# A change to a kernel

A Trainium2 kernel in raw Bass. Each change is traced through the code before it is run; then its result is given, and at the end why.

## The inputs

The reference program's inputs, by name, type and shape:

~~~text
L0_attn_encodings: float32 [1, 4096, 256]
L0_attn_attn_W: float32 [256, 768]
L0_attn_attn_b: float32 [768]
L0_attn_out_W: float32 [256, 256]
L0_attn_out_b: float32 [256]
L0_ffn_gate_w: float32 [256, 64]
L0_ffn_shared_gate_w: float32 [256, 1]
L0_ffn_shared_gate_up_w: float32 [256, 1024]
L0_ffn_shared_down_w: float32 [512, 256]
L0_ffn_expert_gate_up_w: float32 [64, 256, 256]
L0_ffn_expert_down_w: float32 [64, 128, 256]
L0_c: float32 [1, 256]
L0_wmod: float32 [256, 1536]
L1_attn_W_qkv: float32 [16, 256, 48]
L1_attn_W_out: float32 [16, 16, 256]
L1_ffn_gate_w: float32 [12, 256]
L1_ffn_expert_bias: float32 [12]
L1_ffn_w1: float32 [8, 512, 256]
L1_ffn_w2: float32 [8, 256, 512]
L1_c: float32 [1, 256]
L1_wmod: float32 [256, 1536]
~~~

## The kernel

This version passes the check below. Parts that the changes do not touch are left out, as marked.

~~~python
import concourse.bass as bass
import numpy as np
from concourse import mybir
from contextlib import ExitStack
F32 = mybir.dt.float32
BF16 = mybir.dt.bfloat16
I32 = mybir.dt.int32
U32 = mybir.dt.uint32
ALU = mybir.AluOpType
ACT = mybir.ActivationFunctionType
AX = mybir.AxisListType
P = 128
T = 4096
D = 256
KD = D // P
NT = T // P
CH = 512
NC = T // CH
TPC = CH // P
H = 16
HS = D // H
EPS = 1e-5
MASKED = -1e30
PARTS = 3
PAIRS = [(0, 0), (1, 0), (2, 0), (0, 1), (1, 1), (0, 2)]
SR = len(PAIRS) * HS
# ... lines 27 to 33 stand in the diff
IS = 512
ROW0 = D + E0
E1, EZ, F1 = 8, 4, 512
ET = E1 + EZ
class Env:
    pass
def new_sem(nc, e, name):
    e.sems.append(e.layer.enter_context(nc.semaphore(name)))
    return e.sems[-1]
def recycle_semaphores(nc, e):
    with nc.Block() as block:
        @block.sync
        def _(sp):
            for s in e.sems:
                sp.sem_clear(s)
    e.layer.close()
    e.sems = []
def settle(eng):
    eng.nop(nofuse=True)
def flat(ap):
    return ap.rearrange("p o d -> p (o d)")
def setup(nc, e, a):
    with ExitStack() as ctx:
        def sb(name, shape, dt=F32):
            return ctx.enter_context(nc.sbuf_tensor(name, shape, dt))
        def sem(name):
            return new_sem(nc, e, name)
# ... lines 61 to 68 left out
        rows = ctx.enter_context(nc.psum_tensor("rows", [P, 10, D], F32))
# ... lines 70 to 73 left out
        step = sem("setup_step")
        NS = 11
        with nc.Block() as block:
            @block.sync
            def _(sp):
# ... lines 79 to 91 left out
                for c in range(NC):
                    sp.dma_start(e.X[:, c * TPC:(c + 1) * TPC, :], xv[c]).then_inc(x_loaded, 16)
                sp.wait_ge(x_loaded, 16 * NC)
            @block.gpsimd
            def _(pool):
# ... lines 97 to 101 left out
                nc.gpsimd.memset(e.sum4[:, :], 0.0).then_inc(pool_step, 1)
# ... lines 103 to 109 left out
                for g in range(4):
                    pool.wait_ge(pool_step, 6 + g)
                    nc.gpsimd.affine_select(out=e.sum4[:, :], in_=e.sum4[:, :], compare_op=ALU.not_equal, fill=1.0,
                                            base=-VC * g, pattern=[[-1, VC]], channel_multiplier=1).then_inc(pool_step, 1)
                pool.wait_ge(const_made, 3)
                pool.wait_ge(pool_step, 10)
                nc.gpsimd.tensor_copy(e.ident_b[:, :], e.ident[:, :]).then_inc(const_made, 1)
# ... lines 117 to 121 left out
            def _(dve):
                n = [0]
                def link(ins):
                    n[0] += 1
                    ins.then_inc(step, 1)
                    dve.wait_ge(step, n[0])
                dve.wait_ge(silu_done, 1)
                dve.wait_ge(pool_step, 5)
                for l in range(2):
                    for k in range(KD):
                        nc.vector.tensor_scalar(c_rep[:, l, k, :], e.ones[:, :], c_silu[:, l, k:k + 1], None, ALU.mult).then_inc(rep_done, 1)
                dve.wait_ge(mod_done, 1)
                nc.vector.tensor_scalar(e.bias_qk[:, 0:KD], e.bias_qk[:, 0:KD], HS ** -0.5, None, ALU.mult)
# ... lines 135 to 139 left out
                nc.vector.tensor_copy(e.row_sb0[:, :], rows[:, 2, :])
                nc.vector.tensor_scalar(e.row_cb0[:, :], rows[:, 3, :], 1.0, None, ALU.add)
                nc.vector.tensor_copy(e.row_sb1[:, :], rows[:, 6, :])
                nc.vector.tensor_scalar(e.row_cb1[:, :], rows[:, 7, :], 1.0, None, ALU.add)
                for src, dst in ((0, e.row_ga0), (1, e.row_gb0), (4, e.row_ga1), (5, e.row_gb1)):
                    link(nc.vector.tensor_scalar(guard[:, 1, :], rows[:, src, :], 0.0, 2.0, ALU.is_ge, ALU.mult))
                    link(nc.vector.tensor_scalar(guard[:, 1, :], guard[:, 1, :], 1.0, None, ALU.subtract))
                    link(nc.vector.tensor_tensor(guard[:, 0, :], guard[:, 1, :], rows[:, src, :], ALU.mult))
                    link(nc.vector.tensor_scalar(guard[:, 0, :], guard[:, 0, :], 0.25, None, ALU.max))
                    link(nc.vector.tensor_tensor(dst[:, :], guard[:, 0, :], guard[:, 1, :], ALU.mult))
                link(nc.vector.tensor_tensor(e.row_ga1[:, :], e.row_ga1[:, :], rows[:, 8, :], ALU.mult))
                for k in range(KD):
                    nc.vector.tensor_tensor(e.w_out0[:, k, :], w_out0_raw[:, k, :], e.row_ga0[:, :], ALU.mult)
                link(nc.vector.tensor_tensor(e.b_out0[:, :], b_out0_raw[:, :], e.row_ga0[0:1, :], ALU.mult))
            @block.tensor
            def _(pe):
# ... lines 156 to 165 left out
                for j, (l, w) in enumerate(((0, 2), (0, 5), (0, 3), (0, 4), (1, 2), (1, 5), (1, 3), (1, 4))):
                    for k in range(KD):
                        nc.tensor.matmul(rows[:, j, :], c_rep[:, l, k, :], wmod[:, l, k, w * D:(w + 1) * D],
                                         start=(k == 0), stop=(k == KD - 1))
                for k in range(KD):
                    last = nc.tensor.matmul(rows[:, 8, :], e.ones[:, :], w_out1[:, k, :], start=(k == 0), stop=(k == KD - 1))
                last.then_inc(mod_done, 1)
def norm_stats(nc, e, dve, tag, step, stats_ready, root_done, src):
    n = 0
    for t in range(NT):
        nc.vector.bn_stats(e.bn6[:, t, :], src(t)).then_inc(step, 1)
    n += NT
    dve.wait_ge(step, n)
    for t in range(NT):
        nc.vector.bn_aggr(e.mv[:, t, :], e.bn6[:, t, :]).then_inc(step, 1)
    n += NT
    dve.wait_ge(step, n)
    nc.vector.tensor_scalar(e.var[:, :], e.mv[:, :, 1], EPS, None, ALU.add).then_inc(stats_ready, 1)
    dve.wait_ge(root_done, 1)
    nc.vector.reciprocal(e.rstd[:, :], e.root[:, :]).then_inc(step, 1)
    dve.wait_ge(step, n + 1)
    nc.vector.tensor_tensor(e.newt[:, :], e.rstd[:, :], e.rstd[:, :], ALU.mult).then_inc(step, 1)
    dve.wait_ge(step, n + 2)
    nc.vector.tensor_tensor(e.newt[:, :], e.newt[:, :], e.var[:, :], ALU.mult).then_inc(step, 1)
    dve.wait_ge(step, n + 3)
    nc.vector.tensor_scalar(e.newt[:, :], e.newt[:, :], -0.5, 1.5, ALU.mult, ALU.add).then_inc(step, 1)
    dve.wait_ge(step, n + 4)
    nc.vector.tensor_tensor(e.rstd[:, :], e.rstd[:, :], e.newt[:, :], ALU.mult).then_inc(step, 1)
    dve.wait_ge(step, n + 5)
    return n + 5
def project(nc, e, l, w_qkv, bias_v):
    with ExitStack() as ctx:
        def sb(name, shape, dt=F32):
            return ctx.enter_context(nc.sbuf_tensor(f"{name}{l}", shape, dt))
        def ps(name, shape):
            return ctx.enter_context(nc.psum_tensor(f"{name}{l}", shape, F32))
# ... lines 202 to 209 left out
        part = sb("part", [P, 2, PARTS, CH], BF16)
# ... lines 211 to 213 left out
        w_loaded, step, stats_ready, root_done = sem("w_loaded"), sem("step"), sem("stats"), sem("root")
# ... lines 215 to 221 left out
        with nc.Block() as block:
            @block.sync
            def _(sp):
                sp.dma_start(w[:, :, :, :], w_qkv.rearrange("(k p) s n -> p s k n", p=P)).then_inc(w_loaded, 16)
                if bias_v is not None:
                    sp.dma_start(bv[:, :], bias_v.to_broadcast([P, D])).then_inc(w_loaded, 16)
                def body(i):
                    for u in range(2):
                        for m in range(M):
# ... lines 231 to 235 left out
                            sp.dma_start(dst[:, g * P:(g + 1) * P, bass.ds(i * 2 * CH + u * CH, CH)].rearrange("s r t -> r s t"),
# ... lines 237 to 242 left out
            def _(dve):
                if bias_v is None:
                    nc.vector.memset(bv[:, :], 0.0).then_inc(step, 1)
                    dve.wait_ge(step, 1)
                norm_stats(nc, e, dve, l, sem("norm_step"), stats_ready, root_done, lambda t: e.X[:, t, :])
                if bias_v is not None:
                    dve.wait_ge(w_loaded, 32)
                def normalise(i, u):
                    for t in range(TPC):
                        tile = i * 2 * TPC + u * TPC + t
                        nc.vector.tensor_scalar(xn[:, u, t, :], flat(e.X[:, bass.ds(tile, 1), :]),
                                                e.mv[:, bass.ds(tile, 1), 0], e.rstd[:, bass.ds(tile, 1)],
                                                ALU.subtract, ALU.mult).then_inc(xn_ready, 1)
                def rests(i, u, m):
                    dve.wait_ge(first_ready, i * 2 * M + u * M + m + 1)
                    nc.vector.tensor_tensor(rest[:, m % 2, :], t32[:, m % 2, :], part[:, m % 2, 0, :], ALU.subtract).then_inc(rest_ready, 1)
                with dve.Fori(0, NC // 2, 1) as i:
                    for u in range(2):
                        normalise(i, u)
                        for m in range(M):
                            rests(i, u, m)
                        for q in range(TPC // 2):
                            dve.wait_ge(v_ready, i * 2 * 2 + u * 2 + q + 1)
                            for r in range(2):
                                tile = i * 2 * TPC + u * TPC + q * 2 + r
                                nc.vector.tensor_tensor(
                                    e.V[:, :, bass.ds(tile, 1), :].rearrange("p h o c -> p h (o c)"),
# ... lines 270 to 272 left out
            def _(act):
                act.wait_ge(stats_ready, 1)
                nc.scalar.activation(e.root[:, :], e.var[:, :], ACT.Sqrt).then_inc(root_done, 1)
                with act.Fori(0, NC // 2, 1) as i:
                    for u in range(2):
# ... lines 278 to 281 left out
                        for m in range(M):
                            n = i * 2 * M + u * M + m
                            act.wait_ge(qk_ready, n + 1)
                            scale = HS ** -0.5 if m < KD else 1.0
# ... lines 286 to 288 left out
                            else:
                                nc.scalar.activation(t32[:, m % 2, :], qk[:, m % 2, :], ACT.Copy, scale=scale).then_inc(t32_ready, 1)
                            act.wait_ge(t32_ready, n + 1)
                            act.wait_ge(stored[m % 2], (i * M + u * (M // 2) + m // 2) * 16)
                            nc.scalar.activation(part[:, m % 2, 0, :], t32[:, m % 2, :], ACT.Copy).then_inc(first_ready, 1)
                            act.wait_ge(rest_ready, n + 1)
                            nc.scalar.activation(part[:, m % 2, 1, :], rest[:, m % 2, :], ACT.Copy).then_inc(second_ready, 1)
            @block.gpsimd
            def _(pool):
                with pool.Fori(0, NC // 2, 1) as i:
                    for u in range(2):
                        for m in range(M):
                            pool.wait_ge(second_ready, i * 2 * M + u * M + m + 1)
                            nc.gpsimd.tensor_tensor(part[:, m % 2, 2, :], rest[:, m % 2, :], part[:, m % 2, 1, :],
                                                    ALU.subtract).then_inc(third_ready, 1)
            @block.tensor
            def _(pe):
                pe.wait_ge(w_loaded, 16 if bias_v is None else 32)
                with pe.Fori(0, NC // 2, 1) as i:
                    for u in range(2):
                        for k in range(KD):
                            pe.wait_ge(xn_ready, i * 2 * TPC + (u + 1) * TPC)
                            pe.wait_ge(hT_ready, i * 2 * KD + u * KD)
                            for t in range(TPC):
                                last = nc.tensor.transpose(tp[:, k, t * P:(t + 1) * P], xn[:, u, t, k * P:(k + 1) * P], e.ident[:, :])
                            last.then_inc(tp_ready, 1)
                        pe.wait_ge(hT_ready, i * 2 * KD + (u + 1) * KD)
                        for m in range(M):
# ... lines 317 to 320 left out
                            for k in range(KD):
                                last = nc.tensor.matmul(qk[:, m % 2, :], w[:, m // KD, k, (m % KD) * P:(m % KD + 1) * P],
                                                        hT[:, u, k, :], start=(k == 0), stop=(k == KD - 1))
                            last.then_inc(qk_ready, 1)
                        for q in range(TPC // 2):
                            pe.wait_ge(v_taken, i * 2 * TPC + u * TPC)
                            for r in range(2):
                                t = q * 2 + r
                                for k in range(KD):
                                    last = nc.tensor.matmul(vp[:, q, r, :], hT[:, u, k, t * P:(t + 1) * P], w[:, 2, k, :],
                                                            start=(k == 0), stop=(k == KD - 1))
                            last.then_inc(v_ready, 1)
def chunk_plan():
    plan = []
    for h in range(2):
        for j in reversed(range(NC)):
            for u in range(j + 1):
                plan.append((h, j, u, u == 0, u == j))
    return plan
def attention(nc, e, l):
    plan = chunk_plan()
    with ExitStack() as ctx:
        def sb(name, shape, dt=F32):
            return ctx.enter_context(nc.sbuf_tensor(f"{name}_a{l}", shape, dt))
        def ps(name, shape):
            return ctx.enter_context(nc.psum_tensor(f"{name}_a{l}", shape, F32))
        def sem(name):
            return new_sem(nc, e, f"at{l}_{name}")
        q_stack = [sb(f"q_stack{p}", [P, T], BF16) for p in range(2)]
        k_stack = [sb(f"k_stack{p}", [P, T], BF16) for p in range(2)]
# ... lines 351 to 365 stand in the diff
        top_ready, top_taken = sem("top_ready"), sem("top_taken")
        neg_ready, neg_rows_ready, neg_rows_set = sem("neg_ready"), sem("neg_rows_ready"), sem("neg_rows_set")
        out_ready, out_taken = sem("out_ready"), sem("out_taken")
        recip_done, step = sem("recip_done"), sem("step")
        LOADS = 2 * len(PAIRS) * 16
        ITERS = H // 2
        CHUNKS = 2 * NC
        def chunks_before(n):
            return (n // SLOTS) * CHUNKS + sum(1 for x in plan[:n % SLOTS] if x[4])
# ... lines 375 to 381 stand in the diff
                def load(p, head):
                    for n, (a, b) in enumerate(PAIRS):
                        sp.dma_start(q_stack[p][n * HS:(n + 1) * HS, :], e.q_heads[a, bass.ds(head, 1), :, :].rearrange("o r t -> (o r) t")
                                     ).then_inc(loaded[p], 16)
                        sp.dma_start(k_stack[p][n * HS:(n + 1) * HS, :], e.k_heads[b, bass.ds(head, 1), :, :].rearrange("o r t -> (o r) t")
                                     ).then_inc(loaded[p], 16)
                load(0, 0)
                load(1, 1)
                with sp.Fori(0, ITERS - 1, 1) as i:
                    for p in range(2):
                        sp.wait_ge(scores_ready, i * 2 * SLOTS + 2 * (HEAD2 * (p + 1)))
                        load(p, i * 2 + 2 + p)
                sp.wait_ge(scores_ready, (ITERS - 1) * 2 * SLOTS + 2 * HEAD2)
                load(0, 0)
                sp.wait_ge(loaded[0], LOADS * (ITERS + 1))
            @block.gpsimd
            def _(pool):
                for p in range(2):
                    nc.gpsimd.memset(k_stack[p][SR:P, :], 1.0).then_inc(ones_set, 1)
                pool.wait_ge(ones_set, 2)
                nc.gpsimd.memset(v_head[:, :, :, HS:VC], 0.0).then_inc(ones_set, 1)
                pool.wait_ge(ones_set, 3)
                nc.gpsimd.memset(v_head[:, :, :, HS:HS + 1], 1.0).then_inc(ones_set, 1)
                def stage(p, head):
                    nc.gpsimd.tensor_copy(v_head[:, p, :, 0:HS], e.V[:, bass.ds(head, 1), :, :].rearrange("p o t c -> p (o t) c")
                                          ).then_inc(v_staged, 1)
# ... lines 408 to 410 left out
                with pool.Fori(0, ITERS - 1, 1) as i:
                    for p in range(2):
                        pool.wait_ge(pv_done, i * SLOTS + HEAD2 * (p + 1))
                        stage(p, i * 2 + 2 + p)
            @block.tensor
            def _(pe):
                def main_scores(i, n, half):
                    h, j, u, first, last = plan[n % SLOTS]
                    if n > 0:
                        pe.wait_ge(exp_done, i * 2 * SLOTS + 2 * n + half - 1)
                    if half == 0 and first:
                        pe.wait_ge(neg_rows_set, i * CHUNKS + chunks_before(n) + 1)
                    for b in range(2):
                        kb = 2 * half + b
                        diag = u == j
                        c0 = P * kb if diag and j else 0
                        last_mm = nc.tensor.matmul(scores[:, half, b, c0:CH],
                                                   k_stack[h][0:MR, u * CH + kb * P:u * CH + (kb + 1) * P],
                                                   q_stack[h][0:MR, j * CH + c0:(j + 1) * CH], start=True, stop=not diag)
                        if diag:
                            m0 = P * kb if j else 0
                            last_mm = nc.tensor.matmul(scores[:, half, b, m0:P * (kb + 1)], e.ident_b[:, :],
                                                       e.mask_q[:, CH - (P * kb - m0):CH + P], start=False, stop=True)
                    last_mm.then_inc(scores_ready, 1)
                def top_scores(i, n, t):
                    h, j, u, first, last = plan[n % SLOTS]
                    m = 4 * n + t
                    if m >= 2:
                        pe.wait_ge(top_taken, i * TPC * SLOTS + m - 1)
                    if t == 0 and j == NC - 1 and first:
                        pe.wait_ge(loaded[h], i * LOADS + (n // SLOTS + 1) * LOADS)
                    diag = u == j
                    width = P * (t + 1) if diag else CH
                    last_mm = nc.tensor.matmul(tops[:, m % 2, 0:width], q_stack[h][0:SR, j * CH + t * P:j * CH + (t + 1) * P],
                                               k_stack[h][0:SR, u * CH:u * CH + width], start=True, stop=not diag)
# ... lines 446 to 469 stand in the diff
                    pe.wait_ge(exp_done, i * 2 * SLOTS + 2 * n + 2)
                    if first:
                        pe.wait_ge(acc_saved, i * CHUNKS + chunks_before(n))
                        if j == NC - 1:
                            pe.wait_ge(v_staged, i * 2 + h + 1)
                    for kb in range(TPC):
                        c0 = P * kb if u == j and j else 0
                        last_mm = nc.tensor.matmul(acc[VC * kb:VC * (kb + 1), c0:CH], v_head[:, h, u * TPC + kb, :],
                                                   prob[:, n % RING, kb, c0:CH], start=first, stop=last, skip_group_check=True)
                    last_mm.then_inc(pv_done, 1)
                pe.wait_ge(ones_set, 4)
                pe.wait_ge(loaded[1], LOADS)
# ... lines 482 to 489 stand in the diff
                    for n in range(SLOTS):
                        ahead = n + LOOK
                        main_scores(i, n + 1, 0)
                        top_scores(i, ahead, 0)
# ... lines 494 to 513 stand in the diff
                    c0 = 2 * P if u == j and j and half else 0
                    nc.scalar.activation(prob[:, n % RING, 2 * half:2 * half + 2, c0:CH], scores[:, half, :, c0:CH], ACT.Exp
                                         ).then_inc(exp_done, 1)
                def save(i, n):
                    act.wait_ge(pv_done, i * SLOTS + n + 1)
# ... lines 519 to 525 stand in the diff
                    for n in range(SLOTS):
                        if n >= RING:
# ... lines 528 to 583 stand in the diff
            return new_sem(nc, e, f"po_{name}")
        o_in = ctx.enter_context(nc.sbuf_tensor("o_in", [P, 2, TPC, D], F32))
        oT = ctx.enter_context(nc.sbuf_tensor("oT", [P, 2, KD, CH], F32))
        tp = ctx.enter_context(nc.psum_tensor("po_tp", [P, KD, CH], F32))
        y = ctx.enter_context(nc.psum_tensor("po_y", [P, 2, TPC, D], F32))
        staged, turned, oT_ready, y_ready, added = sem("staged"), sem("turned"), sem("oT"), sem("y"), sem("added")
        with nc.Block() as block:
            @block.gpsimd
            def _(pool):
                with pool.Fori(0, NC // 2, 1) as i:
                    for u in range(2):
                        pool.wait_ge(turned, i * 2)
                        nc.gpsimd.tensor_copy(o_in[:, u, :, :], e.O[:, bass.ds(i * 2 * TPC + u * TPC, TPC), :]).then_inc(staged, 1)
            @block.tensor
            def _(pe):
                with pe.Fori(0, NC // 2, 1) as i:
                    for u in range(2):
                        pe.wait_ge(staged, i * 2 + u + 1)
                        pe.wait_ge(oT_ready, (i * 2 + u) * KD)
                        for k in range(KD):
                            for t in range(TPC):
                                last = nc.tensor.transpose(tp[:, k, t * P:(t + 1) * P], o_in[:, u, t, k * P:(k + 1) * P], e.ident[:, :])
                        last.then_inc(turned, 1)
                        pe.wait_ge(oT_ready, (i * 2 + u + 1) * KD)
                        pe.wait_ge(added, i * 2)
                        for t in range(TPC):
                            for k in range(KD):
                                nc.tensor.matmul(y[:, u, t, :], oT[:, u, k, t * P:(t + 1) * P], e.w_out0[:, k, :], start=(k == 0), stop=False)
                            last = nc.tensor.matmul(y[:, u, t, :], e.ones[0:1, :], e.b_out0[:, :], start=False, stop=True)
                        last.then_inc(y_ready, 1)
            @block.scalar
            def _(act):
                with act.Fori(0, NC // 2, 1) as i:
                    for u in range(2):
                        act.wait_ge(turned, i * 2 + u + 1)
                        for k in range(KD):
                            nc.scalar.activation(oT[:, u, k, :], tp[:, k, :], ACT.Copy).then_inc(oT_ready, 1)
            @block.vector
            def _(dve):
                with dve.Fori(0, NC // 2, 1) as i:
                    for u in range(2):
                        dve.wait_ge(y_ready, i * 2 + u + 1)
                        x = e.X[:, bass.ds(i * 2 * TPC + u * TPC, TPC), :]
                        nc.vector.tensor_tensor(x, y[:, u, :, :], x, ALU.add).then_inc(added, 1)
def feed_norm(nc, e, l, gate_w, gate_bias, outs):
    with ExitStack() as ctx:
        def sb(name, shape, dt=F32):
            return ctx.enter_context(nc.sbuf_tensor(f"fn{l}_{name}", shape, dt))
        def ps(name, shape):
            return ctx.enter_context(nc.psum_tensor(f"fn{l}_{name}", shape, F32))
        def sem(name):
            return new_sem(nc, e, f"fn{l}_{name}")
        G = outs
# ... lines 637 to 650 left out
        ld, step, stats_ready, root_done = sem("ld"), sem("step"), sem("stats"), sem("root")
        xn_ready, turned, hT_ready, rows_ready, lg_ready, lg_taken = sem("xn"), sem("turned"), sem("hT"), sem("rows"), sem("lg"), sem("lg_taken")
# ... lines 653 to 656 left out
        NL = 1 if gate_bias is None else 2
        with nc.Block() as block:
            @block.sync
            def _(sp):
                sp.dma_start(gw[:, :, :], gate_w.rearrange("(k p) n -> p k n", p=P)).then_inc(ld, 16)
                if gate_bias is not None:
                    sp.dma_start(gb[:, :], gate_bias).then_inc(ld, 16)
                if l == 0:
                    table = e.table.rearrange("(c t p) w -> c p t w", t=TPC, p=P)
                    with sp.Fori(0, NC // 2, 1) as i:
                        for u in range(2):
                            sp.wait_ge(rows_ready, i * 2 + u + 1)
                            sp.dma_start(table[bass.ds(i * 2 + u, 1), :, :, 0:D].rearrange("o p t w -> (o p) t w"), row_h[:, u, :, :]).then_inc(stored, 16)
                    sp.wait_ge(stored, 16 * NC)
            @block.vector
            def _(dve):
                norm_stats(nc, e, dve, l, sem("norm_step"), stats_ready, root_done, lambda t: e.X[:, t, :])
                if l == 0:
                    dve.wait_ge(rank_ready, 1)
                    nc.vector.tensor_copy(rank[:, :], rank_i[:, :]).then_inc(step, 1)
                    dve.wait_ge(step, 1)
                STEPS = 2
                with dve.Fori(0, NC // 2, 1) as i:
                    for u in range(2):
                        dve.wait_ge(rows_ready, i * 2)
                        dve.wait_ge(turned, i * 2)
                        for t in range(TPC):
                            tile = i * 2 * TPC + u * TPC + t
                            nc.vector.tensor_scalar(xn[:, u, t, :], flat(e.X[:, bass.ds(tile, 1), :]), e.mv[:, bass.ds(tile, 1), 0],
                                                    e.rstd[:, bass.ds(tile, 1)], ALU.subtract, ALU.mult).then_inc(xn_ready, 1)
                        dve.wait_ge(lg_ready, i * 2 + u + 1)
                        logits = e.logits[:, bass.ds(i * 2 * TPC + u * TPC, TPC), :]
                        nc.vector.tensor_copy(logits, lg[:, :, 0:G]).then_inc(lg_taken, 1)
                        if l == 0:
# ... lines 691 to 698 left out
                            nc.vector.tensor_tensor(e.chosen[:, bass.ds(i * 2 * TPC + u * TPC, TPC), :], lg[:, :, 0:E0], left[:, :, :], ALU.not_equal).then_inc(scaled, 1)
                            dve.wait_ge(scaled, i * 2 + u + 1)
                            dve.wait_ge(sel_turned, i * 2)
                            nc.vector.tensor_tensor(sel[:, u, :, :], e.chosen[:, bass.ds(i * 2 * TPC + u * TPC, TPC), :],
                                                    rank[:, bass.ds(i * 2 * TPC + u * TPC, TPC)].rearrange("p (t o) -> p t o", o=1).to_broadcast([P, TPC, E0]),
                                                    ALU.mult).then_inc(sel_ready, 1)
            @block.gpsimd
            def _(pool):
                if l == 0:
                    nc.gpsimd.iota(rank_i[:, :], [[-P, NT]], base=T, channel_multiplier=-1).then_inc(rank_ready, 1)
                with pool.Fori(0, NC // 2, 1) as i:
                    for u in range(2):
# ... lines 711 to 714 left out
                        else:
                            dst = e.H[:, bass.ds(i * 2 * TPC + u * TPC, TPC), :]
                        wide = lambda row: row[:, :].rearrange("p (o d) -> p o d", o=1).to_broadcast([P, TPC, D])
                        nc.gpsimd.tensor_tensor(dst, xn[:, u, :, :], wide(row_c), ALU.mult).then_inc(copied, 1)
# ... lines 719 to 722 left out
            def _(act):
                act.wait_ge(stats_ready, 1)
                nc.scalar.activation(e.root[:, :], e.var[:, :], ACT.Sqrt).then_inc(root_done, 1)
                with act.Fori(0, NC // 2, 1) as i:
                    for u in range(2):
                        act.wait_ge(turned, i * 2 + u + 1)
                        act.wait_ge(lg_ready, i * 2)
                        for k in range(KD):
                            nc.scalar.activation(hTc[:, u, k, :], tp[:, k, :], ACT.Identity,
                                                 bias=e.col[:, sb_ + k:sb_ + k + 1], scale=e.col[:, cb + k:cb + k + 1]).then_inc(hT_ready, 1)
                            nc.scalar.activation(e.hT[:, k, bass.ds(i * 2 * CH + u * CH, CH)], tp[:, k, :], ACT.Identity,
                                                 bias=e.col[:, sb_ + k:sb_ + k + 1], scale=e.col[:, cb + k:cb + k + 1]).then_inc(hT_ready, 1)
                        if l == 0:
                            act.wait_ge(sel_turned, i * 2 + u + 1)
                            nc.scalar.activation(e.order[E0 * u:E0 * (u + 1), bass.ds(i * CH, CH)], turned_sel[E0 * u:E0 * (u + 1), :], ACT.Copy).then_inc(order_ready, 1)
            @block.tensor
            def _(pe):
                pe.wait_ge(ld, 16 * NL)
                with pe.Fori(0, NC // 2, 1) as i:
                    for u in range(2):
                        pe.wait_ge(xn_ready, i * 2 * TPC + (u + 1) * TPC)
                        pe.wait_ge(hT_ready, (i * 2 + u) * 2 * KD)
                        for k in range(KD):
                            for t in range(TPC):
                                last = nc.tensor.transpose(tp[:, k, t * P:(t + 1) * P], xn[:, u, t, k * P:(k + 1) * P], e.ident[:, :])
                        last.then_inc(turned, 1)
# ... lines 749 to 752 left out
                        for t in range(TPC):
                            for k in range(KD):
                                last = nc.tensor.matmul(lg[:, t, 0:G], hTc[:, u, k, t * P:(t + 1) * P], gw[:, k, :],
                                                        start=(k == 0), stop=(k == KD - 1 and gate_bias is None))
                            if gate_bias is not None:
                                last = nc.tensor.matmul(lg[:, t, 0:G], e.ones[0:1, :], gb[:, :], start=False, stop=True)
                        last.then_inc(lg_ready, 1)
                        if l == 0:
                            pe.wait_ge(sel_ready, i * 2 + u + 1)
                            pe.wait_ge(order_ready, i * 2 + u)
                            for t in range(TPC):
                                last = nc.tensor.matmul(turned_sel[E0 * u:E0 * (u + 1), t * P:(t + 1) * P], sel[:, u, t, :], e.ident[:, :],
                                                        start=True, stop=True)
                            last.then_inc(sel_turned, 1)
def shared_expert(nc, e, a):
    with ExitStack() as ctx:
        def sb(name, shape, dt=F32):
            return ctx.enter_context(nc.sbuf_tensor(f"se_{name}", shape, dt))
        def ps(name, shape):
            return ctx.enter_context(nc.psum_tensor(f"se_{name}", shape, F32))
        def sem(name):
            return new_sem(nc, e, f"se_{name}")
        FT = IS // P
# ... lines 776 to 784 left out
        both = sb("both", [E0, 2, CAP])
# ... lines 786 to 795 left out
        with nc.Block() as block:
            @block.sync
            def _(sp):
# ... lines 799 to 803 left out
                with sp.Fori(0, NC, 1) as i:
                    sp.wait_ge(x_ready, i + 1)
                    sp.dma_start(xs[bass.ds(i, 1)].rearrange("o p t d -> (o p) t d"), e.X[:, bass.ds(i * TPC, TPC), :]).then_inc(stored, 16)
# ... lines 807 to 812 left out
            def _(dve):
# ... lines 814 to 821 left out
                nc.vector.tensor_tensor(weight[:, :, :], experts, wide(0), ALU.subtract).then_inc(softmax_in, 1)
# ... lines 823 to 826 left out
                nc.vector.tensor_tensor(weight[:, :, :], weight[:, :, :], wide(2), ALU.mult).then_inc(weight_ready, 1)
                dve.wait_ge(tanh_done, 1)
                nc.vector.tensor_scalar(sig[:, :], sig[:, :], 0.5, 0.5, ALU.mult, ALU.add).then_inc(sig_ready, 1)
                dve.wait_ge(sig_ready, 1)
                with dve.Fori(0, NC // 2, 1) as i:
                    for u in range(2):
                        for f in range(FT):
                            m = u * FT + f
                            dve.wait_ge(silu_ready, i * 2 * FT + m + 1)
                            nc.vector.tensor_tensor(aT[:, u, f, :], silu[:, m % 2, :], up[:, m % 2, 1, :], ALU.mult).then_inc(a_ready, 1)
                            if f % 2 == 0:
# ... lines 838 to 845 left out
                                nc.vector.tensor_copy(cand[:, bass.ds(i * 2 * rounds * 8 + r * 8, 8)], eight[:, r, :]).then_inc(found, 1)
                        dve.wait_ge(y_ready, i * 2 + u + 1)
                        for t in range(TPC):
                            tile = i * 2 * TPC + u * TPC + t
                            nc.vector.scalar_tensor_tensor(shared_y[:, u, t, :], y[:, t, :], sig[:, bass.ds(tile, 1)], e.row_gb0[:, :],
                                                           ALU.mult, ALU.mult).then_inc(y_taken, 1)
# ... lines 852 to 876 left out
            def _(pe):
                pe.wait_ge(ld, 32)
                with pe.Fori(0, NC // 2, 1) as i:
                    for u in range(2):
                        for f in range(FT):
                            m = u * FT + f
                            pe.wait_ge(a_ready, i * 2 * FT + max(m - 1, 0))
                            for s in range(2):
                                for k in range(KD):
                                    last = nc.tensor.matmul(up[:, m % 2, s, :], wu[:, k, s * IS + f * P:s * IS + (f + 1) * P],
                                                            e.hT[:, k, bass.ds(i * 2 * CH + u * CH, CH)], start=(k == 0), stop=(k == KD - 1))
                            last.then_inc(up_ready, 1)
                        pe.wait_ge(a_ready, i * 2 * FT + (u + 1) * FT)
                        pe.wait_ge(y_taken, i * 2 * TPC + u * TPC)
                        for t in range(TPC):
                            for f in range(FT):
                                last = nc.tensor.matmul(y[:, t, :], aT[:, u, f, t * P:(t + 1) * P], wd[:, f, :], start=(f == 0), stop=(f == FT - 1))
                        last.then_inc(y_ready, 1)
                pe.wait_ge(chain, 4 + 2 * (CAP // 8))
                nc.tensor.transpose(tk[:, :], first[:, :], e.ident[0:E0, 0:E0]).then_inc(tk_ready, 1)
def routed_experts(nc, e, a):
    R = 4
    with ExitStack() as ctx:
        def sb(name, shape, dt=F32):
            return ctx.enter_context(nc.sbuf_tensor(f"re_{name}", shape, dt))
        def ps(name, shape):
            return ctx.enter_context(nc.psum_tensor(f"re_{name}", shape, F32))
# ... lines 904 to 907 left out
        rows = sb("rows", [P, R, ROW0])
# ... lines 909 to 924 left out
        with nc.Block() as block:
            @block.sync
            def _(sp):
                with sp.Fori(0, E0 // R, 1) as i:
                    for r in range(R):
                        sp.wait_ge(y_ready, i * R)
                        sp.dma_start(wu[:, r, :, :], a.L0_up[bass.ds(i * R + r, 1)].rearrange("o (k p) n -> p (o k) n", p=P)).then_inc(w_loaded[r], 16)
                        sp.dma_start(wd[:, r, :], a.L0_down[bass.ds(i * R + r, 1)].rearrange("o p n -> (o p) n")).then_inc(w_loaded[r], 16)
            @block.gpsimd
            def _(pool):
                with pool.Fori(0, E0 // R, 1) as i:
                    for r in range(R):
                        nc.gpsimd.tensor_copy(at[:, r, 0:1], e.from_token[:, bass.ds(i * R + r, 1)]).then_inc(at_ready, 1)
# ... lines 938 to 952 left out
            def _(pe):
                def turn(i, r):
                    pe.wait_ge(gathered[r], i * 16 + 16)
                    pe.wait_ge(rT_ready, i * R + max(r - 1, 0))
                    for k in range(KD):
                        last = nc.tensor.transpose(tp[:, r % 2, k, :], rows[:, r, k * P:(k + 1) * P], e.ident[:, :])
                    last.then_inc(tp_ready, 1)
                with pe.Fori(0, E0 // R, 1) as i:
                    for r in range(R):
# ... lines 962 to 965 left out
                        for k in range(KD):
                            last = nc.tensor.matmul(up[:, r % 2, :], rT[:, r % 2, k, :], wu[:, r, k, :], start=(k == 0), stop=(k == KD - 1))
# ... lines 968 to 1030 left out
def feed_experts(nc, e, a):
    with ExitStack() as ctx:
        def sb(name, shape, dt=F32):
            return ctx.enter_context(nc.sbuf_tensor(f"fe_{name}", shape, dt))
        def ps(name, shape):
            return ctx.enter_context(nc.psum_tensor(f"fe_{name}", shape, F32))
        def sem(name):
            return new_sem(nc, e, f"fe_{name}")
        FT = F1 // P
# ... lines 1040 to 1058 left out
        with nc.Block() as block:
# ... lines 1060 to 1142 left out
            def _(pe):
                def hidden(i, p, c):
                    m = p * NC + c
                    for f in range(FT):
                        pe.wait_ge(a_ready, (i * 2 * NC + m - 1) * FT + f + 1 if m else i * 2 * NC * FT)
                        for k in range(KD):
                            last = nc.tensor.matmul(hid[:, f, :], w1[:, p, k, f * P:(f + 1) * P], e.hT[:, k, c * CH:(c + 1) * CH],
                                                    start=(k == 0), stop=(k == KD - 1))
                        last.then_inc(hid_ready, 1)
                def down(i, p, c):
# ... lines 1153 to 1155 left out
                    for t in range(TPC):
                        for f in range(FT):
                            last = nc.tensor.matmul(y[:, c % 2, t, :], aT[:, c % 2, f, t * P:(t + 1) * P], w2[:, p, f, :],
# ... lines 1159 to 1168 left out
def program(nc, a, stop=99):
    e = Env()
    with ExitStack() as ctx:
# ... lines 1172 to 1174 left out
        def sb(name, shape, dt=F32):
            return ctx.enter_context(nc.sbuf_tensor(name, shape, dt))
        def dram(name, shape, dt=F32):
            return nc.dram_tensor(name, shape, dt, kind="Internal").ap()
        e.X = sb("X", [P, NT, D])
        e.ident, e.ident_b = sb("ident", [P, P]), sb("ident_b", [P, P], BF16)
        e.ones, e.sum4 = sb("ones", [P, P]), sb("sum4", [P, VC])
# ... lines 1182 to 1193 left out
        with ExitStack() as att:
            e.V = att.enter_context(nc.sbuf_tensor("V", [P, H, NT, HS], F32))
            e.O = att.enter_context(nc.sbuf_tensor("O", [P, NT, D], F32))
# ... lines 1197 to 1205 left out
        with ExitStack() as ffn:
            e.hT = ffn.enter_context(nc.sbuf_tensor("hT_0", [P, KD, T], F32))
# ... lines 1208 to 1221 left out
        with ExitStack() as att:
            e.V = att.enter_context(nc.sbuf_tensor("V1", [P, H, NT, HS], F32))
            e.O = att.enter_context(nc.sbuf_tensor("O1", [P, NT, D], F32))
# ... lines 1225 to 1230 left out
        with ExitStack() as ffn:
            e.hT = ffn.enter_context(nc.sbuf_tensor("hT_1", [P, KD, T], F32))
            e.H = ffn.enter_context(nc.sbuf_tensor("H_1", [P, NT, D], F32))
# ... lines 1234 to 1284 left out
~~~

## The check

Each version is built for the chip and then run in the instruction-level simulator with its race detector on. The run must end, and the outputs must be finite and agree with the reference within bounds. A version can fail by a data race, a semaphore race, a deadlock, NaN or inf, wrong values, a read of memory that it has not written, or a refusal by the build. The simulator fills memory that was never written with NaN and refuses most reads of bytes that still belong to an earlier tile. The race detector takes semaphore waits and drains, with what follows from them, as order. Queue order serves between TensorE's matmuls and transposes, except in the row-tile case below; on another engine it does not order a compute instruction's write after an earlier compute instruction's read, whatever the distance. It also counts as data races, when nothing orders them, two engines on one PSUM bank and 32-partition quadrant, reads included; two matmuls from different row tiles of one tiling mode into one bank and quadrant; and two Pool instructions in which different Q7 cores both read or both write the same 16 partitions, the cores being counted from each operand's start partition. A wait on an engine's compute instruction covers its earlier compute instructions. Most reads of SBUF or PSUM bytes last written under another tensor's name are refused, padding included.

## Change 1, to the kernel above

~~~diff
--- before.py
+++ after.py
@@ -27,7 +27,7 @@
 MR = SR + PARTS
 VC = 32
 QUADS = NC * (NC + 1) // 2
-LOOK = 11
+LOOK = 12
 SLOTS = 2 * QUADS
 RING = 3
 E0, I0, CAP, TOPK = 64, 128, 128, 8
@@ -351,15 +351,17 @@
         v_head = sb("v_head", [P, 2, NT, VC])
         prob = sb("prob", [P, RING, TPC, CH])
         acc_sb = sb("acc_sb", [P, CH])
-        block_max = sb("block_max", [P, TPC, NC])
+        block_max = sb("block_max", [P, 2, TPC, NC])
         neg_max = sb("neg_max", [P, TPC])
-        neg_rest = sb("neg_rest", [P, 2, TPC])
+        neg_rest = sb("neg_rest", [P, TPC])
         neg_part = sb("neg_part", [P, TPC, PARTS], BF16)
         recip = sb("recip", [P, TPC])
         scores = ps("scores", [P, 2, 2, CH])
         tops = ps("tops", [P, 2, CH])
         acc = ps("acc", [P, CH])
         aux = ps("aux", [P, CH])
+        neg_ps = aux[:, 0:CH // 2].bitcast(BF16)
+        out_ps = aux[:, CH // 2:CH // 2 + TPC * VC].rearrange("p (t c) -> p t c", t=TPC)
         loaded = [sem("loaded0"), sem("loaded1")]
         ones_set, v_staged = sem("ones_set"), sem("v_staged")
         scores_ready, exp_done, pv_done, acc_saved = sem("scores_ready"), sem("exp_done"), sem("pv_done"), sem("acc_saved")
@@ -375,7 +377,7 @@
         def chunk_of(c):
             return (c // NC) % 2, NC - 1 - c % NC
         HEAD2 = QUADS
-        assert not plan[LOOK - 1][4] and not plan[LOOK - 2][4] and SLOTS % RING == 0
+        assert SLOTS % RING == 0 and not any(plan[LOOK - d][4] for d in (1, 2, 3))
         with nc.Block() as block:
             @block.sync
             def _(sp):
@@ -446,24 +448,21 @@
                     if diag:
                         last_mm = nc.tensor.matmul(tops[:, m % 2, t * P:width], e.ident_b[:, :], e.mask_k[:, :], start=False, stop=True)
                     last_mm.then_inc(top_ready, 1)
-                def aux_free(i, rows, outs):
-                    if rows:
-                        pe.wait_ge(neg_rows_set, i * CHUNKS + rows)
+                def neg_rows(i, c, outs):
+                    pe.wait_ge(neg_ready, i * CHUNKS + c + 1)
+                    if c:
+                        pe.wait_ge(neg_rows_set, i * CHUNKS + c)
                     if outs is not None:
                         pe.wait_ge(out_taken, i * CHUNKS + outs)
-                def neg_rows(i, c, outs):
-                    pe.wait_ge(neg_ready, i * CHUNKS + c + 1)
-                    aux_free(i, c, outs)
                     for t in range(TPC):
-                        last_mm = nc.tensor.matmul(aux[SR:SR + PARTS, t * P:(t + 1) * P], neg_part[:, t, :], e.ident_b[:, :],
-                                                   start=True, stop=True)
+                        last_mm = nc.tensor.transpose(neg_ps[SR:SR + PARTS, t * P:(t + 1) * P], neg_part[:, t, :], e.ident_b[:, :])
                     last_mm.then_inc(neg_rows_ready, 1)
                 def outputs(i, c, rows):
                     pe.wait_ge(acc_saved, i * CHUNKS + c + 1)
-                    aux_free(i, rows, c)
+                    pe.wait_ge(out_taken, i * CHUNKS + c)
+                    pe.wait_ge(neg_rows_set, i * CHUNKS + rows)
                     for t in range(TPC):
-                        last_mm = nc.tensor.matmul(aux[:, t * VC:(t + 1) * VC], acc_sb[:, t * P:(t + 1) * P], e.sum4[:, :],
-                                                   start=True, stop=True)
+                        last_mm = nc.tensor.matmul(out_ps[:, t, :], acc_sb[:, t * P:(t + 1) * P], e.sum4[:, :], start=True, stop=True)
                     last_mm.then_inc(out_ready, 1)
                 def weigh(i, n):
                     h, j, u, first, last = plan[n]
@@ -482,8 +481,8 @@
                 for n in range(LOOK):
                     for t in range(TPC):
                         top_scores(0, n, t)
-                    if plan[n][4]:
-                        neg_rows(0, chunks_before(n), None)
+                    if n >= 2 and plan[n - 2][4]:
+                        neg_rows(0, chunks_before(n - 2), None)
                 main_scores(0, 0, 0)
                 main_scores(0, 0, 1)
                 with pe.Fori(0, ITERS, 1) as i:
@@ -494,20 +493,19 @@
                         main_scores(i, n + 1, 1)
                         top_scores(i, ahead, 1)
                         top_scores(i, ahead, 2)
-                        if plan[(ahead - 1) % SLOTS][4]:
-                            neg_rows(i, chunks_before(ahead - 1), chunks_before(max(n - 1, 0)))
+                        if plan[(ahead - 2) % SLOTS][4]:
+                            neg_rows(i, chunks_before(ahead - 2), chunks_before(max(n - 1, 0)))
                         weigh(i, n)
                         top_scores(i, ahead, 3)
                         if n > 0 and plan[n - 1][4]:
-                            outputs(i, chunks_before(n - 1), chunks_before(ahead))
-                        if n == SLOTS - 1:
-                            outputs(i, CHUNKS - 1, chunks_before(ahead))
+                            outputs(i, chunks_before(n - 1), chunks_before(ahead - 1))
+                    outputs(i, CHUNKS - 1, chunks_before(SLOTS + LOOK - 2))
             @block.scalar
             def _(act):
                 def neg_rows_out(i, c):
                     act.wait_ge(neg_rows_ready, i * CHUNKS + c + 1)
                     h, j = chunk_of(c)
-                    nc.scalar.activation(q_stack[h][SR:SR + PARTS, j * CH:(j + 1) * CH], aux[SR:SR + PARTS, :], ACT.Copy).then_inc(neg_rows_set, 1)
+                    nc.scalar.activation(q_stack[h][SR:SR + PARTS, j * CH:(j + 1) * CH], neg_ps[SR:SR + PARTS, :], ACT.Copy).then_inc(neg_rows_set, 1)
                 def exps(i, n, half):
                     h, j, u, first, last = plan[n % SLOTS]
                     act.wait_ge(scores_ready, i * 2 * SLOTS + 2 * n + half + 1)
@@ -519,7 +517,7 @@
                     if chunks_before(n):
                         act.wait_ge(out_ready, i * CHUNKS + chunks_before(n))
                     nc.scalar.activation(acc_sb[:, :], acc[:, :], ACT.Copy).then_inc(acc_saved, 1)
-                for n in range(LOOK):
+                for n in range(LOOK - 2):
                     if plan[n][4]:
                         neg_rows_out(0, chunks_before(n))
                 with act.Fori(0, ITERS, 1) as i:
@@ -528,56 +526,63 @@
                             act.wait_ge(pv_done, i * SLOTS + n - RING + 1)
                         exps(i, n, 0)
                         exps(i, n, 1)
-                        if n and plan[(n + LOOK - 2) % SLOTS][4]:
-                            neg_rows_out(i, chunks_before(n + LOOK - 2))
+                        if n and plan[(n + LOOK - 3) % SLOTS][4]:
+                            neg_rows_out(i, chunks_before(n + LOOK - 3))
                         if n and plan[n - 1][4]:
                             save(i, n - 1)
-                    if plan[(SLOTS + LOOK - 2) % SLOTS][4]:
-                        neg_rows_out(i, chunks_before(SLOTS + LOOK - 2))
                     save(i, SLOTS - 1)
             @block.vector
             def _(dve):
-                CHAIN = 4
-                def tops_down(i, n):
+                CHAIN = 3
+                def top(i, n, t):
                     h, j, u, first, last = plan[n % SLOTS]
+                    m = 4 * n + t
+                    dve.wait_ge(top_ready, i * TPC * SLOTS + m + 1)
+                    width = P * (t + 1) if u == j else CH
+                    nc.vector.tensor_reduce(block_max[:, j % 2, t, u:u + 1], tops[:, m % 2, 0:width], AX.X, ALU.max).then_inc(top_taken, 1)
+                def negate(i, n, s):
+                    j, c = plan[n % SLOTS][1], chunks_before(n)
+                    seen = i * CHUNKS * CHAIN + CHAIN * c
+                    if s == 0:
+                        dve.wait_ge(top_taken, i * TPC * SLOTS + TPC * (n + 1))
+                        if c:
+                            dve.wait_ge(neg_rows_ready, i * CHUNKS + c)
+                        nc.vector.tensor_reduce(neg_part[:, :, 0], block_max[:, j % 2, :, 0:j + 1], AX.X, ALU.max, negate=True)
+                        nc.vector.tensor_reduce(neg_max[:, :], block_max[:, j % 2, :, 0:j + 1], AX.X, ALU.max, negate=True).then_inc(step, 1)
+                    elif s == 1:
+                        dve.wait_ge(step, seen + 1)
+                        nc.vector.tensor_tensor(neg_rest[:, :], neg_max[:, :], neg_part[:, :, 0], ALU.subtract).then_inc(step, 1)
+                    elif s == 2:
+                        dve.wait_ge(step, seen + 2)
+                        nc.vector.tensor_copy(neg_part[:, :, 1], neg_rest[:, :]).then_inc(step, 1)
+                    else:
+                        dve.wait_ge(step, seen + 3)
+                        nc.vector.tensor_tensor(neg_part[:, :, 2], neg_rest[:, :], neg_part[:, :, 1], ALU.subtract).then_inc(neg_ready, 1)
+                def normalise(i, c, s):
+                    h, j = chunk_of(c)
+                    if s == 0:
+                        dve.wait_ge(out_ready, i * CHUNKS + c + 1)
+                        nc.vector.reciprocal(recip[:, :], out_ps[:, :, HS]).then_inc(recip_done, 1)
+                    else:
+                        dve.wait_ge(recip_done, i * CHUNKS + c + 1)
+                        nc.vector.tensor_tensor(e.O[:, j * TPC:(j + 1) * TPC, bass.ds((i * 2 + h) * HS, HS)],
+                                                out_ps[:, :, 0:HS], recip[:, :].rearrange("p (t o) -> p t o", o=1).to_broadcast([P, TPC, HS]),
+                                                ALU.mult).then_inc(out_taken, 1)
+                def tops_down(i, n, out_chunk):
                     for t in range(TPC):
-                        m = 4 * n + t
-                        dve.wait_ge(top_ready, i * TPC * SLOTS + m + 1)
-                        width = P * (t + 1) if u == j else CH
-                        nc.vector.tensor_reduce(block_max[:, t, u:u + 1], tops[:, m % 2, 0:width], AX.X, ALU.max).then_inc(top_taken, 1)
-                    if last:
-                        c = chunks_before(n)
-                        links = i * CHUNKS * CHAIN + CHAIN * c
-                        dve.wait_ge(top_taken, i * TPC * SLOTS + TPC * (n + 1))
-                        nc.vector.tensor_reduce(neg_max[:, :], block_max[:, :, 0:j + 1], AX.X, ALU.max, negate=True).then_inc(step, 1)
-                        dve.wait_ge(step, links + 1)
-                        if c > 0:
-                            dve.wait_ge(neg_rows_ready, i * CHUNKS + c)
-                        nc.vector.tensor_copy(neg_part[:, :, 0], neg_max[:, :]).then_inc(step, 1)
-                        dve.wait_ge(step, links + 2)
-                        nc.vector.tensor_tensor(neg_rest[:, 0, :], neg_max[:, :], neg_part[:, :, 0], ALU.subtract).then_inc(step, 1)
-                        dve.wait_ge(step, links + 3)
-                        nc.vector.tensor_copy(neg_part[:, :, 1], neg_rest[:, 0, :]).then_inc(step, 1)
-                        dve.wait_ge(step, links + 4)
-                        nc.vector.tensor_tensor(neg_part[:, :, 2], neg_rest[:, 0, :], neg_part[:, :, 1], ALU.subtract).then_inc(neg_ready, 1)
-                def normalise(i, c):
-                    h, j = chunk_of(c)
-                    dve.wait_ge(out_ready, i * CHUNKS + c + 1)
-                    sums = aux[:, 0:TPC * VC].rearrange("p (t c) -> p t c", t=TPC)
-                    nc.vector.reciprocal(recip[:, :], sums[:, :, HS]).then_inc(recip_done, 1)
-                    dve.wait_ge(recip_done, i * CHUNKS + c + 1)
-                    nc.vector.tensor_tensor(e.O[:, j * TPC:(j + 1) * TPC, bass.ds((i * 2 + h) * HS, HS)],
-                                            sums[:, :, 0:HS], recip[:, :].rearrange("p (t o) -> p t o", o=1).to_broadcast([P, TPC, HS]),
-                                            ALU.mult).then_inc(out_taken, 1)
+                        top(i, n, t)
+                        if n and plan[(n - 1) % SLOTS][4]:
+                            negate(i, n - 1, t)
+                        if out_chunk is not None and t < 2:
+                            normalise(i, out_chunk, t)
                 for n in range(LOOK):
-                    tops_down(0, n)
+                    tops_down(0, n, None)
                 with dve.Fori(0, ITERS, 1) as i:
                     for n in range(SLOTS):
-                        tops_down(i, n + LOOK)
-                        if n > 0 and plan[n - 1][4]:
-                            normalise(i, chunks_before(n - 1))
-                        if n == SLOTS - 1:
-                            normalise(i, CHUNKS - 1)
+                        tops_down(i, n + LOOK, chunks_before(n - 2) if n > 1 and plan[n - 2][4] else None)
+                    for c in (CHUNKS - 2, CHUNKS - 1):
+                        normalise(i, c, 0)
+                        normalise(i, c, 1)
 def project_out(nc, e):
     with ExitStack() as ctx:
         def sem(name):
~~~

### Trace

1. Hunks in order.
- `LOOK` goes from 11 to 12.
- `block_max` gains a parity axis and `neg_rest` loses one. `neg_ps` is a bf16 view of `aux` bytes 0–1023, `out_ps` covers fp32 columns 256–383. Both lie in the one 2 KiB bank of `aux`.
- The assert now tests `plan[LOOK-1..LOOK-3]`.
- `neg_rows` becomes a bf16 transpose into `neg_ps[96:99]`. `outputs` writes `out_ps` and waits on `out_taken` and `neg_rows_set` inline.
- The PE prologue and loop issue `neg_rows` one slot later, and the last `outputs` moves after the n loop.
- ACT copies from `neg_ps`, its indices shift by one, and the tail `neg_rows_out` is removed.
- On DVE `CHAIN` = 3, `negate` and `normalise` are split into steps between the `top` calls, and `normalise` runs one slot later.

2. Plan. QUADS = 36, SLOTS = 72, CHUNKS = 16, SR = 96. The last flags fall at n = 7, 14, 20, 25, 29, 32, 34, 35 for h = 0, and 43, 50, 56, 61, 65, 68, 70, 71 for h = 1. Slots 9, 10 and 11 are not last, so the assert holds. PSUM use is 4 + 2 + 1 + 1 = 8 banks, unchanged.

3. Operands. The transpose takes bf16 `neg_part` [128,3] and `ident_b` into a bf16 output starting at partition 96. The Trainium skill, PSUM — Partial Sum Buffer, says transposes write the input dtype, and pairs land correctly for unit step, even runs and 4-byte-aligned starts. Runs of 128 at byte 256·t meet that. Each `out_ps` matmul has `start=True` and stays within one bank. All 512 bf16 columns are written before ACT reads them.

4. Counts per trip. PE loop n issues `neg_rows` for slot n+10, n = 0..71, so slots 10..81; the prologue covers 0..9. ACT covers n+9 for n = 1..71, so 10..80. Slot 81 is plan[9], not last, so both give 16. DVE negates slot n+11, so 11..82, again 16, with three `step` increments each, matching `CHAIN = 3`. `outputs` gives 15 + 1. `normalise` covers n−2 = 0..69, chunks 0–13, plus 14 and 15 in the tail: 16. The counts agree.

5. Can the delayed `negate` deadlock `neg_rows`? At PE loop n, `neg_rows` for slot n+10 needs `neg_ready` from DVE `tops_down(n+11)`, t = 3. That needs `top_scores(n+11, 3)`, issued in PE loop n−1. The wait is satisfiable.

6. Does ACT reading `neg_ps` collide in quadrant 3 of the `aux` bank with DVE reading `out_ps`? `normalise(c)` follows `out_ready`, and `outputs` waits `neg_rows_set >= chunks_before(ahead - 1)`, which counts last slots up to n+10, every `neg_rows` issued so far. The next `neg_rows` in loop n+1 waits `out_taken >= chunks_before(n)`, which includes slot n−1's chunk. The later ACT read therefore follows DVE's `out_taken`. Those two waits close it.

7. Can that `out_taken` wait stall? Slot s last gives `outputs` in PE loop s+1. DVE normalises it in loop s+2, after `top(s+14, 0)` and `top(s+14, 1)`. PE loop s+2 issues tops t = 0, 1, 2 of slot s+14 before `neg_rows`. Top t = 2 waits `top_taken >= m - 1`, the t = 0 reduce. All of these are issued in time, so single last slots proceed.

8. Consecutive last slots 34, 35. `outputs` of slot 34 (c = 6) sits at the end of PE loop 35. `outputs` of slot 35 (c = 7) sits at the end of loop 36 and waits `out_taken >= 7`, given by DVE loop 36 at t = 1. In PE loop 36 `neg_rows` tests slot 46, not last. `save(35)` in ACT loop 36 waits `out_ready >= 7`, given in PE loop 35. PE loop 36's `weigh` is a first slot and waits `acc_saved >= 8`, from `save(35)`. No cycle arises.

9. Trip end, slots 70 (c = 14) and 71 (c = 15).
- PE loop 70 outputs nothing. Loop 71 runs `outputs(14)`, waiting `out_taken >= 14`, from chunk 13 (slot 68) in DVE loop 70.
- In loop 71 `neg_rows` tests slot 81, not last. In loop 69 it tests slot 79, last, with outs = `chunks_before(68)` = 13. Chunk 12 (slot 65) is normalised in DVE loop 67, so this passes.
- The tail `outputs(15)` waits `out_taken >= 15`, from DVE's tail `normalise(14)`. DVE loop 71 needs only tops of slot 83, issued earlier. Its rows value is `chunks_before(82)` = 17, set by ACT loop 70.
- Next trip, the first `neg_rows` is slot 14 at n = 4 with outs = 0, so it waits `out_taken >= 16(i+1)`, which orders it after the tail.

10. Does `main_scores` wait on rows not yet made? `main_scores(n+1)` on a first slot needs the rows of a chunk ending at most at n+8. PE issues them in loop n−2 and ACT copies them in loop n−1, after exps that depend on earlier scores. The prologue makes chunk 0 at n = 9. Progress holds.

11. Does the larger look-ahead wait for a load that cannot start? Slot 72 tops are issued at n = 60 and need head-0 scores up to 72, long done. Head h = 1 tops at slot 36 (n = 24) wait on `loaded[1]` under `j == NC - 1 and first`: i·LOADS + LOADS, reloaded after `scores_ready` 144 of the previous trip. This holds.

12. `block_max` write after read. `negate` s = 0 of slot s reads parity j%2 after `top(s+1, 0)` writes the other parity; j goes 0 → 7 at a head change and also alternates. The same parity is rewritten by the chunk after next. The close case is slot 34 (j = 1), read in `tops_down(35)` at t = 0, then `top(36, 0)` writes parity 1 (j = 7), column 0. Between them DVE waits `step >= seen + 1` at s = 1, which covers both reduces. For slot 35 (parity 0) the rewrite comes at slot 44, after the same wait. The order is given.

13. `neg_part`, `neg_max`, `neg_rest`.
- s = 0 writes `neg_part[:, :, 0]` after `neg_rows_ready >= c`, which follows `neg_ready` of chunk c−1 and so all its DVE reads. c is never 0 inside the loop: the values run 1..16.
- Can that wait stall for slots 34/35? `negate(35)` at t = 0 of `tops_down(36)`, in DVE loop 24, needs `neg_rows(34)` from PE loop 24. PE issues it after top t = 2 of slot 36, which waits on the t = 0 reduce only. `top` precedes `negate` on DVE, so `top_taken` arrives. No cycle forms.
- The un-incremented first reduce is covered by the `step` wait on the second.

14. `recip` is rewritten by chunk c+1 after `out_ready >= c+2`, whose `outputs` waited `out_taken >= c+1`. That closes the write after read. `top_taken >= TPC*(n+1)` orders the `block_max` reads after their writes. Numerically, the bf16 output of the reduce replaces the cast copy, and `neg_rest` subtracts the stored part, so the three parts still sum to the negated maximum.

15. Weighing. Counts, waits and bank ordering close on printed lines. The riskiest new access is DVE's delayed `out_ps` read against `neg_rows` and the ACT copy in quadrant 3 of the `aux` bank, closed by `pe.wait_ge(out_taken, i * CHUNKS + outs)` and the `neg_rows_set` wait in `outputs`. A remaining risk is a builder refusal of the bf16 reduce output or of the transpose at partition 96, on which the printed lines do not decide. The forecast is a pass.

Verdict before the run: it passes the check (chance of passing: 66 in 100).

### Result

The version passed the check.

## Why change 1 passed

A near version failed with a data race:

~~~text
PsumBankConflict: PSUM bank conflict (core 0): Activation READ(aux_a0) and the earlier PE WRITE(aux_a0) both use PSUM bank 7, partitions 96-127, and nothing orders them: the earlier instruction is PE instruction #550 and engine Activation is only synchronized with PE instructions through #541.
Prior Instruction I-1813 :  PE Matmult out=[dt.float32@aux_a0_set+352:[[512, 128], [1, 32]]] in=[dt.float32@sum4_set:[[32, 128], [1, 32]], dt.float32@acc_sb_a0_set+384:[[512, 128], [1, 128]]] start_tensor_calc=True stop_tensor_calc=True tile_size=(128, 128) tile_position=(0, 0)  update:S[at0_out_ready]++1
[cut]
~~~

From that version to this one (the hunks that bear on the fault; 2 others are left out):

~~~diff
--- before.py
+++ after.py
@@ -449,14 +449,17 @@
                         last_mm = nc.tensor.matmul(tops[:, m % 2, t * P:width], e.ident_b[:, :], e.mask_k[:, :], start=False, stop=True)
                     last_mm.then_inc(top_ready, 1)
-                def neg_rows(i, c):
+                def neg_rows(i, c, outs):
                     pe.wait_ge(neg_ready, i * CHUNKS + c + 1)
                     if c:
                         pe.wait_ge(neg_rows_set, i * CHUNKS + c)
+                    if outs is not None:
+                        pe.wait_ge(out_taken, i * CHUNKS + outs)
                     for t in range(TPC):
                         last_mm = nc.tensor.transpose(neg_ps[SR:SR + PARTS, t * P:(t + 1) * P], neg_part[:, t, :], e.ident_b[:, :])
                     last_mm.then_inc(neg_rows_ready, 1)
-                def outputs(i, c):
+                def outputs(i, c, rows):
                     pe.wait_ge(acc_saved, i * CHUNKS + c + 1)
                     pe.wait_ge(out_taken, i * CHUNKS + c)
+                    pe.wait_ge(neg_rows_set, i * CHUNKS + rows)
                     for t in range(TPC):
                         last_mm = nc.tensor.matmul(out_ps[:, t, :], acc_sb[:, t * P:(t + 1) * P], e.sum4[:, :], start=True, stop=True)
@@ -492,10 +495,10 @@
                         top_scores(i, ahead, 2)
                         if plan[(ahead - 2) % SLOTS][4]:
-                            neg_rows(i, chunks_before(ahead - 2))
+                            neg_rows(i, chunks_before(ahead - 2), chunks_before(max(n - 1, 0)))
                         weigh(i, n)
                         top_scores(i, ahead, 3)
                         if n > 0 and plan[n - 1][4]:
-                            outputs(i, chunks_before(n - 1))
-                    outputs(i, CHUNKS - 1)
+                            outputs(i, chunks_before(n - 1), chunks_before(ahead - 1))
+                    outputs(i, CHUNKS - 1, chunks_before(SLOTS + LOOK - 2))
             @block.scalar
             def _(act):
~~~

The weak spot is the `aux` bank. `neg_ps` (bytes 0–1023, partitions 96–98) and `out_ps` (fp32 columns 256–383, all partitions) share no bytes, but they share bank 7 and partitions 96–127. The Trainium skill, PSUM — Partial Sum Buffer, states the deciding rule: two engines in one bank and quadrant collide even on disjoint columns. The message agrees.

The near version lacks the two waits that the diff adds. Its prior instruction, I-1813 at `+352` = 256 + 3·32, is the t = 3 matmul of `outputs`. The only Activation read of `aux` in the printed code is the copy in `neg_rows_out`. In PE loop 15, slots 25 and 14 are both last. After `neg_rows` come four `weigh` matmuls, one top matmul and four `outputs` matmuls, nine in all, which fits #541 to #550. The last PE work that ACT waited on was `neg_rows`, through `neg_rows_ready`, and nothing ordered its copy against `outputs`.

This version adds `pe.wait_ge(neg_rows_set, i * CHUNKS + rows)` with `chunks_before(ahead - 1)`. In loop 15 that is 4, which includes slot 25's copy. `pe.wait_ge(out_taken, i * CHUNKS + outs)` keeps the next transposes, and the ACT copy behind them, after DVE's `out_ps` reads; dropping that wait alone is not run. The kernel before the change had both waits in `aux_free`. The chip is not run.

The trace in hindsight. The forecast was right. Step 6 decided it: it treated `aux` by bank and quadrant and closed the risk with the `neg_rows_set` and `out_taken` waits. It posed the question for ACT against DVE, while the near version's message names ACT against the PE write of `outputs`; the same `neg_rows_set` wait orders that pair. Step 1 is false on the timing of `neg_rows`: the prologue issues it two slots later (`n - 2` for `n`), and the loop still issues slot n+10 in loop n, one slot further behind the tops only because `LOOK` grew; step 4 uses the right indices. The doubt in step 15 is settled for the build and the simulator: the bf16 reduce output and the transpose into partition 96 were accepted.

To carry over. When a change splits one PSUM bank into two views with disjoint columns, keep every wait that orders PE, ACT and DVE on that bank and quadrant. Test the loop trips in which both views are used.
